# A change to a kernel

A Trainium2 kernel in raw Bass. Each change is traced through the code before it is run; then its result is given, and at the end why.

## The kernel

This version passes the check below. Parts that the changes do not touch are left out, as marked.

~~~python
from contextlib import ExitStack
import concourse.bass as bass
from concourse import mybir
F32 = mybir.dt.float32
BF16 = mybir.dt.bfloat16
I32 = mybir.dt.int32
ALU = mybir.AluOpType
ACT = mybir.ActivationFunctionType
# ... lines 9 to 16 stand in the diff
def build(nc, x, src, dst, attr, mlp_w, mlp_b, ew1, ew2, bn_g, bn_b,
          wr, w1s, b1s, w2s, b2s, w1p, b1p, w2p, b2p, out):
    N, D = x.shape
    E = src.shape[0]
    L = mlp_w.shape[0]
    X = wr.shape[1]
    F = w1s.shape[1]
    A = attr.shape[1]
    KD = D // P
    KF = F // P
    NT = -(-N // P)
    LAST = N - (NT - 1) * P
    NP = NT * P
    NC = -(-E // P)
    CB = -(-NC // P)
    COLS = CB * P
# ... lines 33 to 47 stand in the diff
        def sb(name, shape, dt=F32):
            return ctx.enter_context(nc.sbuf_tensor(name, shape, dt))
        def sem(name):
            return ctx.enter_context(nc.semaphore(name))
        bank = ctx.enter_context(nc.psum_tensor("bank", [P, 8, 512], F32))
        feat_t = sb("feat_t", [P, KD, NP])
        resid = sb("resid", [P, NT, D])
        ident = sb("ident", [P, P])
        iota_row = sb("iota_row", [P, P])
        dinv = sb("dinv", [P, NT])
        zero = sb("zero", [1, 512], BF16)
        ln_stats = sb("ln_stats", [P, NT, 6])
# ... lines 60 to 64 left out
        src_col = arena[:, 0:COLS].bitcast(I32)
        dst_col = arena[:, COLS:2 * COLS]
        attr_col = arena[:, 2 * COLS:(2 + A) * COLS].rearrange("p (c a) -> p c a", a=A)
        iota_bf = arena[:, (2 + A) * COLS:(2 + A) * COLS + P // 2].bitcast(BF16)
        SET = KD * F + KF * D
        sets = sb("sets", [P, 3 * SET])
# ... lines 71 to 74 left out
        staged = [0]
        def stage(n):
            staged[0] += n
            assert staged[0] <= 3 * SET
            return sets[:, staged[0] - n:staged[0]]
        dst_int = stage(COLS).bitcast(I32).rearrange("p (b e) -> p b e", b=CB)
        src_int = stage(COLS).bitcast(I32).rearrange("p (b e) -> p b e", b=CB)
# ... lines 82 to 89 stand in the diff
        tile_at = stage(NT)
        tile_at_end = stage(NT)
# ... lines 92 to 114 left out
        CG = 8
        RADIX = NT + 1
        row_out = sb("row_out", [P, 2, 4, D])
# ... lines 118 to 122 left out
        row0_scale = stage(NT)
        row0_shift = stage(NT)
# ... lines 125 to 127 left out
        plan_total = plan[:, 2 * NT:2 * NT + 1]
# ... lines 129 to 177 left out
        def turn_edges(pe, i):
# ... lines 179 to 182 left out
            pe.transpose(bank[:, i % 4, 0:P], of, ident[:]).then_inc(turned, 1)
# ... lines 184 to 193 left out
        def wait_past(engine, what, value):
            if not isinstance(value, int) or value > 0:
                engine.wait_ge(what, value)
        def tile_stats(dve, a, b, done):
            assert a % 7 == b % 7 == 0
            with dve.Fori(a // 7, b // 7) as i:
                for u in range(7):
                    dve.bn_stats(tile(ln_stats, i * 7 + u), tile(resid, i * 7 + u)).then_inc(done, 1)
        def tile(ap, t):
            return ap[:, ds(t, 1), :].rearrange("p a s -> p (a s)")
        def nodes(t, n=1):
            return ds(t * P, n * P)
        def gated(engine):
            engine.sem_inc(gate, 1)
# ... lines 208 to 218 left out
            def turn(self, pe, t, s):
                pe.wait_ge(self.ready, t + 1)
                pe.wait_ge(self.placed, t + 1)
                for k in range(KD):
                    mm = pe.transpose(bank[:, self.banks + s, k * P:(k + 1) * P], normed[:, s, k * P:(k + 1) * P],
                                      ident[:])
                mm.then_inc(self.turned, 1)
# ... lines 226 to 230 left out
        def tile_pairs(engine, body, rest=0):
# ... lines 232 to 239 left out
        with nc.Block() as block:
# ... lines 241 to 279 left out
            def _(dve):
# ... lines 281 to 314 left out
                dve.tensor_scalar(hi_half, hi_i, 0.5, None, ALU.add).then_inc(step_in, 1)
# ... lines 316 to 324 left out
                dve.tensor_scalar(ln_std[:], ln_mv[:, :, 1], EPS, None, ALU.add).then_inc(root_in, 1)
# ... lines 326 to 329 left out
                dve.sem_inc(first_norm.placed, 2)
# ... lines 331 to 354 left out
            def _(act):
# ... lines 356 to 359 left out
                def count(t, s):
# ... lines 361 to 367 left out
                    last.then_inc(step_ready, 1)
# ... lines 369 to 372 left out
            def _(pe):
# ... lines 374 to 377 left out
                pe.sem_inc(counted, 2)
                pe.sem_inc(first_norm.turned, 2)
# ... lines 380 to 382 left out
                def count(t, s):
                    if not isinstance(t, int) or t < NT:
                        first_norm.turn(pe, t, s)
                    for h in range(2):
# ... lines 387 to 389 left out
                        for c in range(CG):
                            mm = pe.matmul(bank[:, 4, 0:RADIX] if h == 0 else bank[:, 7, 0:NT], hot_lo[h][:, c, :],
                                           step_hi[:, c, 0:RADIX] if h == 0 else hot_hi[:, c, 0:NT],
                                           start=False, stop=False)
                        mm.then_inc(counted, 1)
                tile_pairs(pe, count, COUNT_STEPS - NT)
# ... lines 396 to 409 stand in the diff
        def in_fours(engine, body):
            def four(v):
                for s in range(4):
# ... lines 413 to 418 stand in the diff
                with nc.allow_non_contiguous_dma(reason="a few hundred parameters"):
# ... lines 420 to 435 stand in the diff
                def link(ins):
# ... lines 437 to 451 stand in the diff
                dve.wait_ge(reduce_out, 1)
                dve.tensor_scalar(first_c, bounds_all[:, 0:NT], -1.0, float(COLS), ALU.mult, ALU.add)
# ... lines 454 to 481 left out
                link(dve.tensor_tensor(total[:, 3:4], total[:, 2:3], total[:, 1:2], ALU.subtract))
                dve.tensor_scalar(plan_total, total[0:1, 3:4], 1.0 / GG, None, ALU.mult)
# ... lines 484 to 499 stand in the diff
                    turn_edges(pe, i)
        room = [0]
        def graph(n):
# ... lines 503 to 517 stand in the diff
        bn_std = sb("bn_std", [P, KD])
        bn_inv = sb("bn_inv", [P, KD])
# ... lines 520 to 537 stand in the diff
        sum_placed = sem("sum_placed")
        mixed = sem("mixed")
        mixed_taken = sem("mixed_taken")
        attr_kept = sem("attr_kept")
# ... lines 542 to 544 left out
        stats2_v = sem("stats2_v")
# ... lines 546 to 548 left out
        row_turned = sem("row_turned")
        row_taken = sem("row_taken")
        rows_stored = [sem(f"rows_stored{i}") for i in range(4)]
# ... lines 552 to 556 left out
        def in_blocks(engine, body):
            def four(v):
                for s in range(4):
                    body(v * 4 + s, s, BT, v)
            loop(engine, NB // 4, four)
            body(NB - 1, 0, 1, NB // 4)
        def counter(engine, name):
            r = engine.alloc_register(name)
            engine.reg_mov(r, 0)
            return r
        MAX_ALL = L * NT * MAXG
        with nc.Block() as block:
            @block.sync
            def _(sp):
                def load(l):
# ... lines 572 to 615 stand in the diff
                g = counter(act, "act_group")
                col = counter(act, "act_column")
# ... lines 618 to 630 stand in the diff
                        act.wait_ge(sum_turned, q + 1)
                        act.activation(summed[:, 0:width], tile(bank, t % 2)[:, 0:width], ACT.Copy,
# ... lines 633 to 641 stand in the diff
                        for k in range(KD):
                            last = act.activation(feat_t[:, k, nodes(t)], bank[:, 3, k * P:(k + 1) * P], ACT.Relu,
                                                  bias=layer_b[:, ds(l, 1), k])
                        last.then_inc(mixed_taken, 1)
# ... lines 646 to 649 left out
                    def tile_steps(t, past):
# ... lines 651 to 655 left out
                        if past >= 1:
                            take(t - 1)
# ... lines 658 to 664 stand in the diff
                    relu(NT - 2)
                    take(NT - 1)
                    relu(NT - 1)
# ... lines 668 to 680 stand in the diff
            @block.vector
            def _(dve):
                g = counter(dve, "dve_group")
                col = counter(dve, "dve_column")
                CHAIN = 4
                def layer(l, first, final):
# ... lines 687 to 704 stand in the diff
                        q = l * NT + t
# ... lines 706 to 712 stand in the diff
                            last = dve.bn_stats(bn_rec[:, k, ds(t, 1), :].rearrange("p a s -> p (a s)"),
                                                feat_t[:, k, ds(t * P, n)])
# ... lines 715 to 735 left out
                    def link(ins):
                        links[0] += 1
                        ins.then_inc(stats_v, 1)
# ... lines 739 to 741 left out
                    for k in range(KD):
                        last = dve.bn_aggr(bn_mv[:, k, :], bn_rec[:, k, :, :].rearrange("p t s -> p (t s)"))
                    link(last)
                    dve.tensor_scalar(bn_var[:], bn_mv[:, :, 1], EPS, None, ALU.add).then_inc(var_ready, 1)
                    dve.wait_ge(std_ready, l + 1)
                    link(dve.reciprocal(bn_inv[:], bn_std[:]))
                    link(dve.tensor_tensor(bn_scale[:], bn_inv[:], tile(layer_g, l), ALU.mult))
                    assert links[0] == CHAIN
# ... lines 750 to 774 stand in the diff
            @block.tensor
# ... lines 776 to 799 stand in the diff
                    def turn(t):
                        q = l * NT + t
                        pe.wait_ge(attr_kept, q + 1)
                        pe.wait_ge(sum_taken, q + 3)
# ... lines 804 to 810 stand in the diff
                            pe.wait_ge(sum_placed, q + 2)
# ... lines 812 to 816 left out
                        for k in range(KD):
                            pe.matmul(o, mix_w[:, KD + k, c], summed_t[:, k, :], start=False, stop=False)
# ... lines 819 to 837 stand in the diff
                    pe.wait_ge(mix_made, l + 1)
                    gated(pe)
                    with pe.Fori(1, NT) as t:
                        tile_steps(t, 1)
                    pe.matmul(into(NT), zero[:, 0:P], zero[:, 0:width], start=False, stop=True).then_inc(chunk_end, 1)
# ... lines 843 to 845 left out
                    for i in range(NB):
                        pe.wait_ge(applied, l * NB + i + 1)
                        for t in range(i * BT, min(i * BT + BT, NT), 2):
                            pe.wait_ge(row_taken, l * NPAIR + t // 2 + 1)
                            for u in range(min(2, NT - t)):
                                for k in range(KD):
# ... lines 852 to 858 stand in the diff
        route_w = sb("route_w", [P, KD, X])
# ... lines 860 to 883 left out
        with nc.Block() as block:
# ... lines 885 to 896 left out
            def _(dve):
                dve.wait_ge(stats2_v, NT)
                for t in range(NT):
                    last = dve.bn_aggr(ln_mv[:, t, :], ln_stats[:, t, :])
                last.then_inc(stats2_v, 1)
                dve.wait_ge(stats2_v, NT + 1)
                dve.tensor_scalar(ln_std[:], ln_mv[:, :, 1], EPS, None, ALU.add).then_inc(var2_ready, 1)
                dve.wait_ge(std2_ready, 1)
                dve.reciprocal(ln_rstd[:], ln_std[:]).then_inc(stats2_v, 1)
                dve.wait_ge(stats2_v, NT + 2)
                dve.scalar_tensor_tensor(ln_shift[:], ln_mv[:, :, 0], -1.0, ln_rstd[:], ALU.mult, ALU.mult)\
                    .then_inc(ln_ready, 1)
                dve.sem_inc(second_norm.placed, 2)
# ... lines 910 to 924 left out
            def _(act):
                act.wait_ge(var2_ready, 1)
                act.activation(ln_std[:], ln_std[:], ACT.Sqrt).then_inc(std2_ready, 1)
                act.wait_ge(ln_ready, 2)
                tile_pairs(act, lambda t, s: second_norm.normalise(act, t, s))
            @block.tensor
            def _(pe):
                pe.wait_ge(bias1_in, 32)
                pe.transpose(bank[:, 2, 0:(X + 1) * KF], bias1_rows[0:(X + 1) * KF, :],
                             ident[0:(X + 1) * KF, 0:(X + 1) * KF]).then_inc(bias1_turned, 1)
                pe.wait_ge(route_w_in, 16)
                pe.sem_inc(second_norm.turned, 2)
                LAG = 2
                def logits(i):
                    nt = min(4, NT - i * 4)
                    pe.wait_ge(second_norm.placed, i * 4 + nt + 2)
# ... lines 941 to 945 left out
                    mm.then_inc(logits_ready, 1)
# ... lines 947 to 964 left out
                mm.then_inc(logits_done, 1)
# ... lines 966 to 980 left out
        before = room(P // 2).bitcast(BF16)
# ... lines 982 to 990 left out
            def _(pool):
                imp = dict(allow_small_or_imprecise_dtypes=True)
                pool.iota(order, [[-1, X]], X, 0, **imp).then_inc(route_c, 1)
                pool.iota(node_no, [[P, NT]], 0, 1, **imp).then_inc(route_c, 1)
                pool.memset(ones_b, 1.0).then_inc(route_c, 1)
                pool.wait_ge(route_c, 3)
                pool.affine_select(out=before, in_=ones_b, compare_op=ALU.is_gt, fill=0.0, base=0,
                                   pattern=[[1, P]], channel_multiplier=-1).then_inc(route_c, 1)
            @block.scalar
            def _(act):
                act.wait_ge(shifted, 1)
                act.activation(prob, prob2, ACT.Exp).then_inc(powers, 1)
            @block.tensor
            def _(pe):
                pe.wait_ge(picked, 1)
                pe.wait_ge(route_c, 4)
                pe.matmul(bank[:, 5, 0:NT * X], before, picks_b, start=True, stop=True)
                pe.matmul(bank[:, 6, 0:NT * X], ones_b, picks_b, start=True, stop=True).then_inc(ranked, 1)
# ... lines 1009 to 1080 left out
        turned_rows = mix_w[:, :, :].rearrange("p (s k) n -> p s k n", s=2)
# ... lines 1082 to 1171 left out
            def _(act):
                act.sem_inc(shared.hidden_ready, 4)
                with act.Fori(0, NS1) as b:
                    shared.scalar(act, b, shared_bias, TB)
# ... lines 1176 to 1197 left out
            def _(pe):
                pe.sem_inc(shared.down_done, KF)
                with pe.Fori(0, NS1) as b:
                    shared.tensor(pe, b, 2, lambda k: feat_t[:, k, nodes(b * TB, TB)], TB)
# ... lines 1202 to 1210 left out
        def experts(engine, name, body, before=None, after=None):
# ... lines 1212 to 1258 left out
            def _(act):
                def body(e, s, at):
                    routed.scalar(act, at, lambda c: bias1[:, ds(e * KF + c, 1)], TB)
                act.sem_inc(routed.hidden_ready, 4)
                experts(act, "act_blocks", body)
# ... lines 1264 to 1282 left out
                def turn(at):
                    pe.wait_ge(rows_in, at * 16 + 16)
                    pe.wait_ge(rows_placed, at + 1)
                    for k in range(KD):
                        for u in range(TB):
                            mm = pe.transpose(bank[:, 6, (k * TB + u) * P:(k * TB + u + 1) * P],
                                              block_in[:, u, k * P:(k + 1) * P], ident[:])
                    mm.then_inc(rows_turned, 1)
# ... lines 1291 to 1317 left out
            def _(sp):
                def store(t, u, i, p):
                    sp.wait_ge(added, t + 1)
                    gated(sp)
                    sp.dma_start(out[ds(t * P, p), :], tile(resid, t)[0:p, :]).then_inc(stored[u], 16)
                fours(sp, store)
                sp.wait_ge(stored[0], 16 * (NT // 4 + 1))
                for u in range(1, 4):
                    sp.wait_ge(stored[u], 16 * (NT // 4))
# ... lines 1327 to 1351 left out
                def add(t, u, i):
                    dve.wait_ge(fetched_in[u], i * 32 + 32)
                    for w in range(2):
                        dve.scalar_tensor_tensor(tile(resid, t), fetched[:, w, u, :], tile(weight_of, t)[:, w:w + 1],
                                                 tile(resid, t), ALU.mult, ALU.add)\
                            .then_inc([half_added, added][w], 1)
                        if w == 0:
                            dve.wait_ge(half_added, t + 1)
# ... lines 1360 to 1369 left out
            def _(pe):
                with pe.Fori(NS1, NS) as b:
                    shared.tensor(pe, b, 2, lambda k: feat_t[:, k, nodes(b * TB, TB)], TB)
                shared.tensor(pe, NS, 2, lambda k: feat_t[:, k, nodes(NT - 1)], 1)
# ... lines 1374 to 1376 left out
_OUTS = [((6250, 256), 'float32')]
# ... lines 1378 to 1393 left out
    got = tuple(r.results[0][f"out_{i}_dram"] for i in range(len(_OUTS)))
    return got[0]
~~~

## The check

Each version is built for the chip and then run in the instruction-level simulator with its race detector on. The run must end, and the outputs must be finite and agree with the reference within bounds. A version can fail by a data race, a semaphore race, a deadlock, NaN or inf, wrong values, a read of memory that it has not written, or a refusal by the build. The simulator fills memory that was never written with NaN and refuses most reads of bytes that still belong to an earlier tile. The race detector takes semaphore waits and drains, with what follows from them, as order. Queue order serves between TensorE's matmuls and transposes, except in the row-tile case below; on another engine it does not order a compute instruction's write after an earlier compute instruction's read, whatever the distance. It also counts as data races, when nothing orders them, two engines on one PSUM bank and 32-partition quadrant, reads included; two matmuls from different row tiles of one tiling mode into one bank and quadrant; and two Pool instructions in which different Q7 cores both read or both write the same 16 partitions, the cores being counted from each operand's start partition. A wait on an engine's compute instruction covers its earlier compute instructions. Most reads of SBUF or PSUM bytes last written under another tensor's name are refused, padding included.

## Change 1, to the kernel above

~~~diff
--- before.py
+++ after.py
@@ -9,8 +9,10 @@
 AX_X = mybir.AxisListType.X
 ds = bass.ds
 P = 128
-K = 8
-GG = 2
+K = 4
+GG = 4
+R = 4
+PARTS = 3
 MINS = 1
 EPS = 1e-5
 FAR = 1000000
@@ -33,15 +35,17 @@
     FULLC = E // P
     REST = E - FULLC * P
     MAXG = -(-NC // K) + GG + 1
-    W0 = D + 1
+    HW = PARTS * D
+    W0 = HW + 2
+    AP3 = PARTS * A
     TB = 2
     TOK = TB * P
     EACH = -(-N // TOK)
     MAXB = 2 * N // TOK + X
     assert KD == 2 and NC + K * (MINS + GG + 1) < COLS and REST > 0 and L >= 3
     assert (NT - 1) % 4 == 0 and NT * X <= 512
-    rows0 = nc.dram_tensor("rows0", (NP, W0), F32).ap()
-    rows = nc.dram_tensor("rows", (NP, D), F32).ap()
+    rows0 = nc.dram_tensor("rows0", (NP, W0), BF16).ap()
+    rows = nc.dram_tensor("rows", (NP, HW), BF16).ap()
     expert_in = nc.dram_tensor("expert_in", ((MAXB + 1) * TOK, D), F32).ap()
     expert_out = nc.dram_tensor("expert_out", (MAXB * TOK, D), F32).ap()
     with ExitStack() as ctx:
@@ -82,8 +86,8 @@
         dst_f = stage(COLS).rearrange("p (b e) -> p b e", b=CB)
         src_f = stage(COLS).rearrange("p (b e) -> p b e", b=CB)
         dst_ii = stage(COLS).bitcast(I32)
-        row0_out = sets[:, 0:4 * 4 * (W0 + 3)].rearrange("p (s t d) -> p s t d", s=4, t=4)
-        assert staged[0] >= 4 * 4 * (W0 + 3)
+        row0_out = sets[:, 0:2 * 4 * W0 // 2].bitcast(BF16).rearrange("p (s t d) -> p s t d", s=2, t=4)
+        assert staged[0] >= 2 * 4 * W0 // 2
         attr_in = stage(COLS * A).rearrange("p (b e a) -> p b e a", b=CB, a=A)
         c_lo = stage(CB)
         c_hi = stage(CB)
@@ -396,14 +400,17 @@
                 pe.matmul(bank[:, 4, 0:RADIX], zero[:, 0:P], zero[:, 0:RADIX], start=False, stop=True)
                 pe.matmul(bank[:, 7, 0:NT], zero[:, 0:P], zero[:, 0:NT], start=False, stop=True).then_inc(counted, 1)
         mix_w = sb("mix_w", [P, 2 * KD, D])
-        edge_w = sb("edge_w", [P, KD, A])
+        edge_w = sb("edge_w", [P, KD, PARTS, A])
         layer_b = sb("layer_b", [P, L, KD])
         layer_g = sb("layer_g", [P, L, KD])
         layer_s = sb("layer_s", [P, L, KD])
         chunk_end = sem("chunk_end")
-        row0_a = sem("row0_a")
         row0_v = sem("row0_v")
-        row0_stored = [sem(f"row0_stored{i}") for i in range(4)]
+        row0_hi = sem("row0_hi")
+        row0_rest = sem("row0_rest")
+        row0_mid = sem("row0_mid")
+        row0_lo = sem("row0_lo")
+        row0_stored = [sem(f"row0_stored{i}") for i in range(2)]
         params_in = sem("params_in")
         edge_w_zero = sem("edge_w_zero")
         plan_v = sem("plan_v")
@@ -413,6 +420,8 @@
                     body(v * 4 + s, s, 4, v)
             loop(engine, NT // 16, four)
             body(NT // 4, 0, 1, NT // 16)
+        NR0 = -(-NT // 4)
+        row0_f = row_out
         with nc.Block() as block:
             @block.sync
             def _(sp):
@@ -420,16 +429,16 @@
                     sp.dma_start(layer_b[:], mlp_b.rearrange("l (k p) -> p l k", p=P)).then_inc(params_in, 16)
                     sp.dma_start(layer_g[:], bn_g.rearrange("l (k p) -> p l k", p=P)).then_inc(params_in, 16)
                     sp.dma_start(layer_s[:], bn_b.rearrange("l (k p) -> p l k", p=P)).then_inc(params_in, 16)
-                def store(i, s, nt, v):
-                    sp.wait_ge(row0_v, i + 1)
-                    sp.wait_ge(row0_a, i + 1)
-                    gated(sp)
-                    sp.dma_start(rows0[nodes(i * 4, nt), :].rearrange("(t p) d -> p t d", p=P),
-                                 row0_out[:, s, 0:nt, 0:W0]).then_inc(row0_stored[s], 16)
-                in_fours(sp, store)
+                for i in range(NR0):
+                    nt = min(4, NT - i * 4)
+                    sp.wait_ge(row0_hi, i + 1)
+                    sp.wait_ge(row0_mid, i + 1)
+                    sp.wait_ge(row0_lo, i + 1)
+                    sp.dma_start(rows0[i * 4 * P:(i * 4 + nt) * P, :].rearrange("(t p) d -> p t d", p=P),
+                                 row0_out[:, i % 2, 0:nt, :]).then_inc(row0_stored[i % 2], 16)
                 sp.wait_ge(params_in, 48)
-                for s in range(4):
-                    sp.wait_ge(row0_stored[s], 16 * (NT // 16 + (s == 0)))
+                for s in range(2):
+                    sp.wait_ge(row0_stored[s], 16 * ((NR0 + 1 - s) // 2))
             @block.vector
             def _(dve):
                 n = [0]
@@ -437,15 +446,28 @@
                     n[0] += 1
                     ins.then_inc(plan_v, 1)
                     dve.wait_ge(plan_v, n[0])
-                def scale(i, s, nt, v):
-                    wait_past(dve, row0_stored[s], v * 16)
-                    for u in range(2, nt):
-                        dve.tensor_scalar(row0_out[:, s, u, 0:D], tile(resid, i * 4 + u),
-                                          row0_scale[:, ds(i * 4 + u, 1)], row0_shift[:, ds(i * 4 + u, 1)],
-                                          ALU.mult, ALU.add)
-                    dve.tensor_copy(row0_out[:, s, 0:nt, D:W0], dinv[:, ds(i * 4, nt)].unsqueeze(2))\
-                        .then_inc(row0_v, 1)
-                in_fours(dve, scale)
+                def whole(i):
+                    if i >= 2:
+                        dve.wait_ge(row0_lo, i - 1)
+                        dve.wait_ge(row0_mid, i - 1)
+                    for u in range(min(4, NT - i * 4)):
+                        t = i * 4 + u
+                        last = dve.tensor_scalar(row0_f[:, i % 2, u, :], resid[:, t, :], row0_scale[:, t:t + 1],
+                                                 row0_shift[:, t:t + 1], ALU.mult, ALU.add)
+                    last.then_inc(row0_v, 1)
+                def rest(i):
+                    nt = min(4, NT - i * 4)
+                    dve.wait_ge(row0_v, i + 1)
+                    dve.wait_ge(row0_hi, i + 1)
+                    dve.tensor_copy(row0_out[:, i % 2, 0:nt, HW:W0].bitcast(F32),
+                                    dinv[:, i * 4:i * 4 + nt].unsqueeze(2))
+                    dve.tensor_tensor(row0_f[:, i % 2, 0:nt, :], row0_f[:, i % 2, 0:nt, :],
+                                      row0_out[:, i % 2, 0:nt, 0:D], ALU.subtract).then_inc(row0_rest, 1)
+                whole(0)
+                for i in range(NR0):
+                    if i + 1 < NR0:
+                        whole(i + 1)
+                    rest(i)
                 dve.memset(edge_w[:], 0.0).then_inc(edge_w_zero, 1)
                 for i in range(2 * CB, len(TURNS)):
                     place_edges(dve, i)
@@ -484,16 +506,31 @@
                 dve.tensor_scalar(plan_first, start_g[0:1, :], float(K), None, ALU.mult)
             @block.scalar
             def _(act):
-                def scale(i, s, nt, v):
-                    wait_past(act, row0_stored[s], v * 16)
-                    if not isinstance(v, int):
-                        gated(act)
-                    for u in range(min(nt, 2)):
-                        last = act.activation(row0_out[:, s, u, 0:D], tile(resid, i * 4 + u), ACT.Identity,
-                                              bias=row0_shift[:, ds(i * 4 + u, 1)],
-                                              scale=row0_scale[:, ds(i * 4 + u, 1)])
-                    last.then_inc(row0_a, 1)
-                in_fours(act, scale)
+                def high(i):
+                    if i >= 2:
+                        act.wait_ge(row0_stored[i % 2], 16 * (i // 2))
+                    for u in range(min(4, NT - i * 4)):
+                        t = i * 4 + u
+                        last = act.activation(row0_out[:, i % 2, u, 0:D], resid[:, t, :], ACT.Identity,
+                                              bias=row0_shift[:, t:t + 1], scale=row0_scale[:, t:t + 1])
+                    last.then_inc(row0_hi, 1)
+                def middle(i):
+                    nt = min(4, NT - i * 4)
+                    act.wait_ge(row0_rest, i + 1)
+                    act.activation(row0_out[:, i % 2, 0:nt, D:2 * D], row0_f[:, i % 2, 0:nt, :], ACT.Copy)\
+                        .then_inc(row0_mid, 1)
+                high(0)
+                for i in range(NR0):
+                    if i + 1 < NR0:
+                        high(i + 1)
+                    middle(i)
+            @block.gpsimd
+            def _(pool):
+                for i in range(NR0):
+                    nt = min(4, NT - i * 4)
+                    pool.wait_ge(row0_mid, i + 1)
+                    pool.tensor_tensor(row0_out[:, i % 2, 0:nt, 2 * D:HW], row0_f[:, i % 2, 0:nt, :],
+                                       row0_out[:, i % 2, 0:nt, D:2 * D], ALU.subtract).then_inc(row0_lo, 1)
             @block.tensor
             def _(pe):
                 for i in range(2 * CB, len(TURNS)):
@@ -503,15 +540,18 @@
             room[0] += n
             assert room[0] <= 3 * SET
             return sets[:, room[0] - n:room[0]]
-        got = graph(K * 264).rearrange("p (j d) -> p j d", j=K)
-        hot = graph(K * P).rearrange("p (j n) -> p j n", j=K)
-        hot_2 = graph(K * P).rearrange("p (j n) -> p j n", j=K)
-        index = sb("index", [P, K], I32)
-        summed = sb("summed", [P, D + 1 + A])
-        edge_sum = sb("edge_sum", [P, NT, A])
+        GW = W0 + AP3 + 2
+        got = graph(R * K * GW // 2).bitcast(BF16).rearrange("p (j d) -> p j d", d=GW)
+        hot = graph(R * K * P // 2).bitcast(BF16).rearrange("p (j n) -> p j n", n=P)
+        hot_2 = graph(R * K * P // 2).bitcast(BF16).rearrange("p (j n) -> p j n", n=P)
+        attr_rest = graph(2 * K * A).rearrange("p (s j a) -> p s j a", s=2, a=A)
+        row_rest = graph(4 * 2 * D).rearrange("p (s t d) -> p s t d", s=4, t=2)
+        index = sb("index", [P, R * K], I32)
+        summed = sb("summed", [P, D + AP3])
+        edge_sum = sb("edge_sum", [P, NT, AP3])
         summed_t = sb("summed_t", [P, KD, P])
-        edge_sum_t = sb("edge_sum_t", [A, P])
-        edge_mix = sb("edge_mix", [A, D])
+        edge_sum_t = sb("edge_sum_t", [AP3, P])
+        edge_mix = sb("edge_mix", [AP3, D])
         bn_rec = graph(KD * NT * 6).rearrange("p (k t s) -> p k t s", k=KD, s=6)
         bn_mv = sb("bn_mv", [P, KD, 2])
         bn_var = sb("bn_var", [P, KD])
@@ -520,18 +560,26 @@
         bn_scale = sb("bn_scale", [P, KD])
         bn_prod = sb("bn_prod", [P, KD])
         bn_shift = sb("bn_shift", [P, KD])
-        new_rows = graph(4 * 4 * D).rearrange("p (s t d) -> p s t d", s=4, t=4)
+        new_rows = sets[:, 0:4 * 4 * HW // 2].bitcast(BF16).rearrange("p (s t d) -> p s t d", s=4, t=4)
+        assert 4 * 4 * HW // 2 <= R * K * GW // 2
         BT = 4
         NB = NT // BT + 1
         NPAIR = NT // 2 + 1
-        WA = W0 + A
+        WA = D + AP3
         layer_in = sem("layer_in")
         mix_ready = sem("mix_ready")
         mix_made = sem("mix_made")
         index_ready = sem("index_ready")
-        gathered = [sem(f"gathered{j}") for j in range(K)]
+        gathered = [sem(f"gathered{r}") for r in range(R)]
+        landed = sem("landed")
         hot_in = sem("hot_in")
-        chunk_done = sem("chunk_done")
+        attr_v = sem("attr_v")
+        group_done = sem("group_done")
+        rows_v = sem("rows_v")
+        rows_hi = sem("rows_hi")
+        rows_rest = sem("rows_rest")
+        rows_mid = sem("rows_mid")
+        rows_lo = sem("rows_lo")
         sum_done = sem("sum_done")
         sum_taken = sem("sum_taken")
         sum_turned = sem("sum_turned")
@@ -572,44 +620,63 @@
                     with nc.allow_non_contiguous_dma(reason="the edge weights by features: 4 columns"):
                         sp.dma_start(mix_w[:], mlp_w[ds(l, 1), :, :].rearrange("a (k p) n -> p (a k) n", p=P))\
                             .then_inc(layer_in, 16)
-                        sp.dma_start(edge_w[:, 0, A - 1:A], ew1[ds(l, 1), :, :].rearrange("a b p -> p (a b)"))\
-                            .then_inc(layer_in, 16)
-                        sp.dma_start(edge_w[:, 1, 0:A - 1], ew2[ds(l, 1), :, :].rearrange("a j p -> p (a j)"))\
-                            .then_inc(layer_in, 16)
+                        for part in range(PARTS):
+                            sp.dma_start(edge_w[:, 0, part, A - 1:A], ew1[ds(l, 1), :, :].rearrange("a b p -> p (a b)"))\
+                                .then_inc(layer_in, 16)
+                            sp.dma_start(edge_w[:, 1, part, 0:A - 1], ew2[ds(l, 1), :, :].rearrange("a j p -> p (a j)"))\
+                                .then_inc(layer_in, 16)
+                quad = counter(sp, "sp_quad")
+                steps = sp.value_load(plan_total, min_val=1, max_val=NT * MAXG)
                 def layer(l, first, final):
+                    with sp.Fori(0, steps):
+                        now = sp.snap(quad, min_val=0, max_val=MAX_ALL)
+                        for r in range(R):
+                            sp.wait_ge(gathered[r], now * (16 * K) + 16 * K)
+                            sp.sem_inc(landed, 1)
+                        sp.reg_add(quad, quad, 1)
                     if final:
                         return
                     sp.wait_ge(mixed, (l + 1) * NT + 1)
                     gated(sp)
                     load(l + 1)
-                    def store(i, s, nt, v):
-                        sp.wait_ge(row_taken, l * NPAIR + i * (BT // 2) + (nt + 1) // 2 + 4)
+                    for i in range(NB):
+                        nt = min(BT, NT - i * BT)
+                        sp.wait_ge(rows_lo, l * NPAIR + i * (BT // 2) + (nt + 1) // 2 + 4)
                         gated(sp)
-                        sp.dma_start(rows[nodes(i * BT, nt), :].rearrange("(t p) d -> p t d", p=P),
-                                     new_rows[:, s, 0:nt, :]).then_inc(rows_stored[s], 16)
-                    in_blocks(sp, store)
+                        sp.dma_start(rows[i * BT * P:(i * BT + nt) * P, :].rearrange("(t p) d -> p t d", p=P),
+                                     new_rows[:, i % 4, 0:nt, :]).then_inc(rows_stored[i % 4], 16)
                 load(0)
                 in_layers(sp, layer)
             @block.gpsimd
             def _(pool):
-                g = counter(pool, "pool_group")
+                quad = counter(pool, "pool_quad")
                 steps = pool.value_load(plan_total, min_val=1, max_val=NT * MAXG)
                 def layer(l, first, final):
                     if not first:
                         for s in range(4):
                             pool.wait_ge(rows_stored[s], l * (16 * (NB // 4 + (s == 0))))
                         gated(pool)
-                    width = W0 if first else D
+                    width = W0 if first else HW
                     with pool.Fori(0, steps):
-                        for u in range(GG):
-                            now = pool.snap(g, min_val=0, max_val=MAX_ALL)
-                            for j in range(K):
-                                pool.wait_ge(index_ready, now * K + j + 1)
-                                gated(pool)
+                        now = pool.snap(quad, min_val=0, max_val=MAX_ALL)
+                        for r in range(R):
+                            pool.wait_ge(index_ready, now * R + (r + 1))
+                            gated(pool)
+                            for j in range(r * K, r * K + K):
                                 pool.indirect_dma_start(
                                     got[:, j, 0:width], None, rows0 if first else rows,
-                                    bass.IndirectOffsetOnAxis(ap=index[:, j:j + 1], axis=0)).then_inc(gathered[j], 16)
-                            pool.reg_add(g, g, 1)
+                                    bass.IndirectOffsetOnAxis(ap=index[:, j:j + 1], axis=0)).then_inc(gathered[r], 16)
+                        pool.reg_add(quad, quad, 1)
+                    if final:
+                        return
+                    for p in range(NPAIR):
+                        w = min(2, NT - p * 2)
+                        pool.wait_ge(rows_mid, l * NPAIR + p + 1)
+                        gated(pool)
+                        into = new_rows[:, p // 2 % 4, p % 2 * 2:p % 2 * 2 + w, :]
+                        pool.tensor_tensor(into[:, :, 2 * D:HW], row_rest[:, p % 4, 0:w, :], into[:, :, D:2 * D],
+                                           ALU.subtract).then_inc(rows_lo, 1)
+                pool.sem_inc(rows_lo, 4)
                 in_layers(pool, layer)
             @block.scalar
             def _(act):
@@ -618,13 +685,13 @@
                 def indices():
                     now = act.snap(g, min_val=0, max_val=MAX_ALL)
                     c = act.snap(col, min_val=0, max_val=COLS - K)
-                    for j in range(K):
-                        act.wait_ge(chunk_done, now * K + j + 1)
-                        act.activation(index[:, j:j + 1], src_col[:, ds(c + j, 1)], ACT.Copy).then_inc(index_ready, 1)
+                    act.wait_ge(group_done, now + 1)
+                    gated(act)
+                    act.activation(index[:, ds(now % R * K, K)], src_col[:, ds(c, K)], ACT.Copy).then_inc(index_ready, 1)
                     act.reg_add(g, g, 1)
                     act.reg_add(col, col, K)
                 def layer(l, first, final):
-                    width = W0 + A if first else D
+                    width = WA if first else D
                     def take(t):
                         q = l * NT + t
                         act.wait_ge(sum_done, q + 1)
@@ -633,9 +700,9 @@
                                        scale=dinv[:, ds(t, 1)]).then_inc(sum_taken, 1)
                         if first:
                             act.wait_ge(sum_taken, q + 3)
-                            act.activation(tile(edge_sum, t), summed[:, W0:WA], ACT.Copy).then_inc(attr_kept, 1)
+                            act.activation(tile(edge_sum, t), summed[:, D:WA], ACT.Copy).then_inc(attr_kept, 1)
                         else:
-                            act.activation(summed[:, W0:WA], tile(edge_sum, t), ACT.Copy).then_inc(attr_kept, 1)
+                            act.activation(summed[:, D:WA], tile(edge_sum, t), ACT.Copy).then_inc(attr_kept, 1)
                     def relu(t):
                         act.wait_ge(mixed, l * NT + t + 2)
                         gated(act)
@@ -658,7 +725,7 @@
                         indices()
                     tile_steps(0, 0)
                     act.wait_ge(mix_ready, l + 1)
-                    act.activation(edge_mix[:], bank[0:A, 4, 0:D], ACT.Copy).then_inc(mix_made, 1)
+                    act.activation(edge_mix[:], bank[0:AP3, 4, 0:D], ACT.Copy).then_inc(mix_made, 1)
                     tile_steps(1, 1)
                     with act.Fori(2, NT) as t:
                         tile_steps(t, 2)
@@ -668,13 +735,42 @@
                     act.wait_ge(var_ready, l + 1)
                     act.activation(bn_std[:], bn_var[:], ACT.Sqrt).then_inc(std_ready, 1)
                     act.wait_ge(coeffs, l + 1)
-                    def apply(i, s, nt, v):
+                    def apply(i):
+                        nt = min(BT, NT - i * BT)
                         for k in range(KD):
-                            span = feat_t[:, k, nodes(i * BT, nt)]
+                            span = feat_t[:, k, i * BT * P:(i * BT + nt) * P]
                             last = act.activation(span, span, ACT.Identity if final else ACT.Relu,
                                                   bias=bn_shift[:, k:k + 1], scale=bn_scale[:, k:k + 1])
                         last.then_inc(applied, 1)
-                    in_blocks(act, apply)
+                    def high(p):
+                        w = min(2, NT - p * 2)
+                        act.wait_ge(row_taken, l * NPAIR + p + 5)
+                        gated(act)
+                        if p % 2 == 0 and p // 2 >= 4:
+                            i = p // 2
+                            act.wait_ge(rows_stored[i % 4], l * (16 * (NB // 4 + (i % 4 == 0))) + i // 4 * 16)
+                            gated(act)
+                        act.activation(new_rows[:, p // 2 % 4, p % 2 * 2:p % 2 * 2 + w, 0:D], row_rest[:, p % 4, 0:w, :],
+                                       ACT.Copy).then_inc(rows_hi, 1)
+                    def middle(p):
+                        w = min(2, NT - p * 2)
+                        act.wait_ge(rows_rest, l * NPAIR + p + 1)
+                        gated(act)
+                        act.activation(new_rows[:, p // 2 % 4, p % 2 * 2:p % 2 * 2 + w, D:2 * D], row_rest[:, p % 4, 0:w, :],
+                                       ACT.Copy).then_inc(rows_mid, 1)
+                    if final:
+                        for i in range(NB):
+                            apply(i)
+                        return
+                    apply(0)
+                    apply(1)
+                    for p in range(NPAIR):
+                        if p % 2 == 0 and p // 2 + 2 < NB:
+                            apply(p // 2 + 2)
+                        high(p)
+                        if p:
+                            middle(p - 1)
+                    middle(NPAIR - 1)
                 act.sem_inc(sum_taken, 2)
                 act.sem_inc(mixed_taken, 1)
                 in_layers(act, layer)
@@ -687,18 +783,33 @@
                     def hots(t, shared):
                         now = dve.snap(g, min_val=0, max_val=MAX_ALL)
                         c = dve.snap(col, min_val=0, max_val=COLS - K)
+                        at = now % R * K
+                        dve.wait_ge(group_done, now + 1)
+                        gated(dve)
                         for j in range(K):
-                            dve.wait_ge(chunk_done, now * K + j + 1)
-                            ins = dve.tensor_scalar(hot[:, j, :], iota_row[:], dst_col[:, ds(c + j, 1)],
+                            ins = dve.tensor_scalar(tile(hot, at + j), iota_bf, dst_col[:, ds(c + j, 1)],
                                                     neg_base[:, ds(t, 1)], ALU.subtract, ALU.is_equal)
                             if shared:
-                                ins = dve.tensor_scalar(hot_2[:, j, :], iota_row[:], dst_col[:, ds(c + j, 1)],
+                                ins = dve.tensor_scalar(tile(hot_2, at + j), iota_bf, dst_col[:, ds(c + j, 1)],
                                                         neg_base_2[:, ds(t, 1)], ALU.subtract, ALU.is_equal)
-                            if first:
-                                dve.wait_ge(gathered[j], now * 16 + 16)
-                                ins = dve.tensor_scalar(got[:, j, W0:WA], tile(attr_col, c + j),
-                                                        got[:, j, D:W0], None, ALU.mult)
-                            ins.then_inc(hot_in, 1)
+                        if first:
+                            dve.wait_ge(landed, now + 1)
+                            gated(dve)
+                            here = got[:, ds(at, K), :]
+                            def attr_part(n):
+                                return here[:, :, W0 + n * A:W0 + n * A + A]
+                            def then(n, ins):
+                                ins.then_inc(attr_v, 1)
+                                dve.wait_ge(attr_v, now * 4 + n)
+                                gated(dve)
+                            then(1, dve.tensor_tensor(attr_rest[:, 0, :, :], attr_col[:, ds(c, K), :],
+                                                      here[:, :, HW:W0].bitcast(F32).to_broadcast([P, K, A]), ALU.mult))
+                            then(2, dve.tensor_copy(attr_part(0), attr_rest[:, 0, :, :]))
+                            then(3, dve.tensor_tensor(attr_rest[:, 1, :, :], attr_rest[:, 0, :, :], attr_part(0),
+                                                      ALU.subtract))
+                            then(4, dve.tensor_copy(attr_part(1), attr_rest[:, 1, :, :]))
+                            ins = dve.tensor_tensor(attr_part(2), attr_rest[:, 1, :, :], attr_part(1), ALU.subtract)
+                        ins.then_inc(hot_in, 1)
                         dve.reg_add(g, g, 1)
                         dve.reg_add(col, col, K)
                     def place(t):
@@ -706,7 +817,7 @@
                         dve.wait_ge(sum_turned, q + 2)
                         dve.wait_ge(mixed, q + 1)
                         dve.tensor_copy(summed_t[:], bank[:, 2, 0:D].rearrange("p (k n) -> p k n", k=KD))
-                        dve.tensor_copy(edge_sum_t[:], bank[0:A, 2, D:D + P]).then_inc(sum_placed, 1)
+                        dve.tensor_copy(edge_sum_t[:], bank[0:AP3, 2, D:D + P]).then_inc(sum_placed, 1)
                     def stats(t, n):
                         dve.wait_ge(mixed_taken, l * NT + t + 2)
                         for k in range(KD):
@@ -750,25 +861,44 @@
                     dve.tensor_tensor(bn_prod[:], bn_mv[:, :, 0], bn_scale[:], ALU.mult).then_inc(coeffs2, 1)
                     dve.wait_ge(coeffs2, l + 1)
                     dve.tensor_tensor(bn_shift[:], tile(layer_s, l), bn_prod[:], ALU.subtract).then_inc(coeffs, 1)
-                    def take(i, s, nt, v):
-                        if not final:
-                            wait_past(dve, rows_stored[s], l * (16 * (NB // 4 + (s == 0))) + v * 16)
-                        for u in range(0, nt, 2):
-                            t = i * BT + u
-                            w = min(2, nt - u)
-                            dve.wait_ge(row_turned, l * NPAIR + i * (BT // 2) + u // 2 + 1)
-                            turned_rows = bank[:, 4 + (2 * s + u // 2) % 4, 0:w * D].rearrange("p (t d) -> p t d", t=w)
-                            if final:
-                                here = resid[:, ds(t, w), :]
-                                dve.tensor_tensor(here, turned_rows, here, ALU.add).then_inc(row_taken, 1)
-                                dve.wait_ge(row_taken, l * NPAIR + i * (BT // 2) + u // 2 + 5)
-                                for v2 in range(w):
-                                    dve.bn_stats(tile(ln_stats, t + v2), tile(resid, t + v2)).then_inc(stats2_v, 1)
-                            else:
-                                dve.tensor_tensor(new_rows[:, s, u:u + w, :], turned_rows,
-                                                  dinv[:, ds(t, w)].unsqueeze(2).to_broadcast([P, w, D]), ALU.mult)\
-                                    .then_inc(row_taken, 1)
-                    in_blocks(dve, take)
+                    def turned_pair(p, w):
+                        dve.wait_ge(row_turned, l * NPAIR + p + 1)
+                        gated(dve)
+                        return bank[:, 4 + p % 4, 0:w * D].rearrange("p (t d) -> p t d", t=w)
+                    def whole(p):
+                        w = min(2, NT - p * 2)
+                        dve.wait_ge(rows_lo, l * NPAIR + p + 1)
+                        gated(dve)
+                        dve.tensor_tensor(row_rest[:, p % 4, 0:w, :], turned_pair(p, w),
+                                          dinv[:, p * 2:p * 2 + w].unsqueeze(2).to_broadcast([P, w, D]), ALU.mult)\
+                            .then_inc(row_taken, 1)
+                    def rest(p):
+                        w = min(2, NT - p * 2)
+                        dve.wait_ge(rows_hi, l * NPAIR + p + 1)
+                        gated(dve)
+                        dve.tensor_tensor(row_rest[:, p % 4, 0:w, :], row_rest[:, p % 4, 0:w, :],
+                                          new_rows[:, p // 2 % 4, p % 2 * 2:p % 2 * 2 + w, 0:D], ALU.subtract)\
+                            .then_inc(rows_rest, 1)
+                    def add_final(p):
+                        w = min(2, NT - p * 2)
+                        here = resid[:, p * 2:p * 2 + w, :]
+                        dve.tensor_tensor(here, turned_pair(p, w), here, ALU.add).then_inc(row_taken, 1)
+                    def final_stats(p):
+                        dve.wait_ge(row_taken, l * NPAIR + p + 5)
+                        for t in range(p * 2, min(p * 2 + 2, NT)):
+                            dve.bn_stats(ln_stats[:, t, :], resid[:, t, :]).then_inc(stats2_v, 1)
+                    if final:
+                        add_final(0)
+                        for p in range(NPAIR):
+                            if p + 1 < NPAIR:
+                                add_final(p + 1)
+                            final_stats(p)
+                        return
+                    whole(0)
+                    for p in range(NPAIR):
+                        if p + 1 < NPAIR:
+                            whole(p + 1)
+                        rest(p)
                 dve.sem_inc(row_taken, 4)
                 dve.sem_inc(sum_placed, 1)
                 in_layers(dve, layer)
@@ -776,24 +906,36 @@
             def _(pe):
                 g = counter(pe, "pe_group")
                 def layer(l, first, final):
-                    width = W0 + A if first else D
+                    width = WA if first else D
                     def into(t):
                         return tile(bank, t % 2)[:, 0:width]
                     def sums(t, last=False, more=()):
                         now = pe.snap(g, min_val=0, max_val=MAX_ALL)
+                        at = now % R * K
                         if last:
                             pe.wait_ge(sum_taken, l * NT + t + 2)
+                            gated(pe)
+                        pe.wait_ge(landed, now + 1)
+                        gated(pe)
+                        pe.wait_ge(hot_in, now + 1)
+                        gated(pe)
+                        def add(t, ones, j, start, stop):
+                            here = tile(got, at + j)
+                            for n in range(PARTS):
+                                mm = pe.matmul(tile(bank, t % 2)[:, 0:D], tile(ones, at + j), here[:, n * D:n * D + D],
+                                               start=start and n == 0, stop=stop and not first and n == PARTS - 1)
+                            if first:
+                                mm = pe.matmul(tile(bank, t % 2)[:, D:WA], tile(ones, at + j), here[:, W0:W0 + AP3],
+                                               start=False, stop=stop)
+                            return mm
                         for j in range(K):
-                            pe.wait_ge(gathered[j], now * 16 + 16)
-                            pe.wait_ge(hot_in, now * K + j + 1)
-                            mm = pe.matmul(into(t), hot[:, j, :], got[:, j, 0:width], start=False,
-                                           stop=last and j == K - 1)
-                            if last and j == K - 1:
-                                mm.then_inc(sum_done, 1)
+                            mm = add(t, hot, j, False, last and j == K - 1)
                             if last:
-                                mm = pe.matmul(into(t + 1), hot_2[:, j, :], got[:, j, 0:width], start=j == 0,
-                                               stop=False)
-                            mm.then_inc(chunk_done, 1)
+                                if j == K - 1:
+                                    mm.then_inc(sum_done, 1)
+                                mm = add(t + 1, hot_2, j, j == 0, False)
+                            if j == K - 1:
+                                mm.then_inc(group_done, 1)
                             if j in more:
                                 more[j]()
                         pe.reg_add(g, g, 1)
@@ -804,7 +946,7 @@
                         pe.wait_ge(sum_placed, q + 1)
                         for k in range(KD):
                             pe.transpose(bank[:, 2, k * P:(k + 1) * P], summed[:, k * P:(k + 1) * P], ident[:])
-                        pe.transpose(bank[0:A, 2, D:D + P], summed[:, W0:WA], ident[:]).then_inc(sum_turned, 1)
+                        pe.transpose(bank[0:AP3, 2, D:D + P], summed[:, D:WA], ident[:]).then_inc(sum_turned, 1)
                     def mix(t, f):
                         q = l * NT + t
                         if f == 0:
@@ -819,19 +961,19 @@
                         mm = pe.matmul(o, edge_mix[:, c], edge_sum_t[:], start=False, stop=True)
                         if f == KD - 1:
                             mm.then_inc(mixed, 1)
-                    pe.wait_ge(layer_in, (l + 1) * 48)
+                    pe.wait_ge(layer_in, (l + 1) * (16 + 32 * PARTS))
                     if not first:
                         pe.wait_ge(applied, l * NB)
                     pe.wait_ge(row_taken, l * NPAIR + 4)
                     for k in range(KD):
-                        mm = pe.matmul(bank[0:A, 4, 0:D], edge_w[:, k, :], mix_w[:, KD + k, :],
+                        mm = pe.matmul(bank[0:AP3, 4, 0:D], edge_w[:, k, :, :].rearrange("p n a -> p (n a)"), mix_w[:, KD + k, :],
                                        start=k == 0, stop=k == KD - 1)
                     mm.then_inc(mix_ready, 1)
                     def tile_steps(t, past):
                         n = pe.value_load(plan_groups[:, ds(t, 1)], min_val=MINS, max_val=MAXG)
                         with pe.Fori(0, n):
                             sums(t)
-                        sums(t, True, {0: lambda: turn(t - 1), 2: lambda: mix(t - 1, 0), 4: lambda: mix(t - 1, 1)}
+                        sums(t, True, {0: lambda: turn(t - 1), 2: lambda: mix(t - 1, 0), 3: lambda: mix(t - 1, 1)}
                              if past else ())
                     pe.matmul(into(0), zero[:, 0:P], zero[:, 0:width], start=True, stop=False)
                     tile_steps(0, 0)
@@ -852,7 +994,7 @@
                                     mm = pe.transpose(bank[:, 4 + t // 2 % 4, ds(u * D + k * P, P)],
                                                       feat_t[:, k, (t + u) * P:(t + u + 1) * P], ident[:])
                             mm.then_inc(row_turned, 1)
-                pe.sem_inc(chunk_done, K)
+                pe.sem_inc(group_done, R)
                 pe.sem_inc(sum_turned, 1)
                 pe.sem_inc(mixed, 1)
                 in_layers(pe, layer)
~~~

### Trace

1. The diff in order.
- Constants: K 8→4, GG 2→4, new R=4, PARTS=3.
- `rows0`, `rows` become BF16, widths W0=HW+2 and HW=3·D.
- `row0_out` becomes two BF16 slots in `sets`; `row0_f = row_out`.
- `edge_w` gains a PARTS axis.
- First rows are split by `whole`, `high`, `rest`, `middle` and a Pool subtraction, with `row0_v/hi/rest/mid/lo` and two `row0_stored`.
- `got`, `hot`, `hot_2`, `index` become rings of R·K columns; new `attr_rest`, `row_rest`; `new_rows` overlays `got`.
- SP counts `gathered[r]` into `landed`; `chunk_done` becomes `group_done`.
- `hots`, `indices`, `sums` work per group.
- The layer tail becomes a pair pipeline over `row_taken`, `rows_hi/rest/mid/lo`.
- `edge_sum`, `edge_sum_t`, `edge_mix` widen to AP3; the `layer_in` count changes; `mix` moves to j=3.

2. Shapes. The output shape gives N=6250, D=256, so NT=49, NPAIR=25, NB=13, NR0=13. HW=768, W0=770. `row0_out` takes 2·4·770/2=3080 words, less than the old 4·4·260=4160 at the same place. The f32 view at `HW:W0` starts at byte 1536 of a 1540-byte row, so it is 4-byte aligned. If A=4 (the load's note says 4 columns), AP3=12, GW=784, `got`=6272 words, and `new_rows`=6144 fits the new assertion.

3. Does `graph` overflow `sets`? New: 6272+1024+1024+32+2048+588=10988 words, against the old 2112+1024+1024+588+4096=8844. The limit is 12·F words. F is not printed; 8844 forces F≥768, and F=1024 gives 12288. The capacity cannot be formed exactly, so a small risk stays. Growth outside `sets` is about 1.6 KB, mostly `edge_sum`.

4. First-row pipeline, i=0,1,2. Vector runs whole(0), whole(1), rest(0), whole(2). Scalar runs high(0), high(1), middle(0), high(2). rest(0) needs `row0_hi` 1; middle(0) needs `row0_rest` 1; Pool needs `row0_mid` 1; then the store goes. whole(2) needs `row0_lo` and `row0_mid` at 1, so the readers of `row0_f` slot 0 are done. high(2) needs `row0_stored[0]` at 16. No cycle appears. At i=12, high waits 16·6 on slot 0, set by blocks 0,2,…,10. Final counts are (13+1)//2=7 and 13//2=6, matching the stores.

5. Could the `dinv` copy race with the store? It precedes the subtraction that increments `row0_rest`, and the store waits `row0_mid`, which follows that. The slot was free because `row0_hi` follows the earlier store's wait. The RAW on `row0_f` is closed by `dve.wait_ge(row0_v, i + 1)`.

6. The gather ring. `pe.sem_inc(group_done, R)` starts at 4, so `act.wait_ge(group_done, now + 1)` for group g means group g−4 is finished. Group 0 waits 1, group 3 waits 4, group 4 waits 5 and so needs group 0. Index columns `now % R * K` match Pool's `range(r * K, r * K + K)`, with number quad·R+r. Each quad puts 4·16=64 on `gathered[r]`; SP waits `now * 64 + 64`, all of it. The next quad's gathers on that semaphore need `index_ready`, then group_done, then `landed`, so no partial count can satisfy it. The Trainium skill's warning on two DMAs sharing a semaphore concerns a wait for less than everything in flight, which is not the case here. Since GG=R, `plan_total` steps of R groups cover the total.

7. `hots`. The ring slot is freed by the same wait. Can `attr_rest[:, 1]` be overwritten while the last subtraction of the previous group still reads it, since that one signals only `hot_in`? The next group's then(1) increments and waits `attr_v`, and a wait on an engine's compute instruction covers its earlier compute instructions; then(3) comes later. Closed. Slot 0's readers, then(2) and then(3), are waited directly. `attr_part(2)` is covered by `hot_in`, which PE awaits. `iota_bf` is an existing arena view; its writing lines are left out, but 0..127 are exact in bf16.

8. PSUM in `add`. Width D+12=268 stays in one bank. For t+1 only n=0 at j=0 starts; its clear covers the whole bank, so the edge matmul with start=False overwrites, as the Trainium skill's PSUM page states. For the current tile, bits were set by that earlier start or the opening zero matmul. Bank reuse: sum_taken ≥ l·NT+t+2 with initial 2 means tile t−1 was taken. The `turn` transpose of 12 columns writes `bank[0:AP3, 2, D:D + P]`, matching the readers. The three weight copies sum the three attribute parts.

9. Loads: 1+2·3=7 DMAs, 112 per layer, equal to `16 + 32 * PARTS`. `more` keys 0, 2, 3 are all below K=4. Neither `hots` nor `indices` of a group needs PE progress inside that group, so a mix at j=3 gets its placed sum.

10. Tail, p=0..4. `rows_lo` starts at 4, so whole(4) needs 5, pair 0's low part; middle(0) runs after high(1) and rest(0) precedes whole(4). PE's bank 4+p%4 is freed by `row_taken` as before. high(8), block 4, waits `l * 64 + 16` on slot 0: block 0's store, needing rows_lo for pairs 0 and 1, whose middles came at p=1 and p=2. The last SP wait is 24+1+4=29, all 25 pairs. Per layer slot 0 has 4 stores and the others 3, matching Pool's wait before the next gathers.

11. Does `new_rows` overwrite `got` in use? The first `high` needs `row_taken`, which needs PE's `row_turned`, which follows every sum; the gathers had landed. The next layer's gathers wait for all stores, and SP's wait on `rows_lo` carries the hi→rest→mid→lo chain. Later layers read only columns 0:768, which the gather rewrites. `row_rest` lies outside `new_rows`.

12. Operand rules: Pool touches only SBUF; bf16 outputs go to SBUF, not PSUM; both matmul operands are bf16. The raw halves of `dinv` move only by DMA and are read back as F32.

13. No fault is established. Open risks are F against 10988 words and unprinted plan lines that use K and GG. The riskiest new access is the `new_rows` overlay on `got`, closed by `act.wait_ge(row_taken, l * NPAIR + p + 5)` and Pool's `rows_stored` waits. The forecast is a pass.

Verdict before the run: it passes the check (chance of passing: 77 in 100).

### Result

The version produced NaN or inf.

~~~text
NonfiniteError: sets has 40 nan elements, 0.010146103896103896%
~~~

## Trying a fix

The message counts 40 NaN elements in a read of `sets`. Its percentage makes the whole 394240 elements, which is 128·4·770: one four-tile slot of `row0_out` read as BF16, as the store to `rows0` reads it. Columns `HW:W0` hold the fp32 words that `rest` copies from `dinv`. Read as two bf16 values, the low half of a finite word can have exponent bits all ones; nodes of equal degree likely share such a word. The BF16 declaration of `rows0` set this off, and step 12 passed over it. The transfer needs a type in which every element is finite. F32 gives that: a pair takes its exponent from its finite upper bf16, and `dinv` stays whole. The first layer's gather has the same slip; `rows` carries only true bf16 parts.

~~~diff
--- before.py
+++ after.py
@@ -45,5 +45,5 @@
     assert KD == 2 and NC + K * (MINS + GG + 1) < COLS and REST > 0 and L >= 3
     assert (NT - 1) % 4 == 0 and NT * X <= 512
-    rows0 = nc.dram_tensor("rows0", (NP, W0), BF16).ap()
+    rows0 = nc.dram_tensor("rows0", (NP, W0 // 2), F32).ap()
     rows = nc.dram_tensor("rows", (NP, HW), BF16).ap()
     expert_in = nc.dram_tensor("expert_in", ((MAXB + 1) * TOK, D), F32).ap()
@@ -436,5 +436,5 @@
                     sp.wait_ge(row0_lo, i + 1)
                     sp.dma_start(rows0[i * 4 * P:(i * 4 + nt) * P, :].rearrange("(t p) d -> p t d", p=P),
-                                 row0_out[:, i % 2, 0:nt, :]).then_inc(row0_stored[i % 2], 16)
+                                 row0_out[:, i % 2, 0:nt, :].bitcast(F32)).then_inc(row0_stored[i % 2], 16)
                 sp.wait_ge(params_in, 48)
                 for s in range(2):
@@ -665,5 +665,6 @@
                             for j in range(r * K, r * K + K):
                                 pool.indirect_dma_start(
-                                    got[:, j, 0:width], None, rows0 if first else rows,
+                                    got[:, j, 0:width].bitcast(F32) if first else got[:, j, 0:width],
+                                    None, rows0 if first else rows,
                                     bass.IndirectOffsetOnAxis(ap=index[:, j:j + 1], axis=0)).then_inc(gathered[r], 16)
                         pool.reg_add(quad, quad, 1)
~~~

Both transfers move the same 1540 bytes per row, now as 385 fp32 elements, none of which is NaN when the bf16 parts and `dinv` are finite. Strides 770 and, for A=4, 784 are even, so the casts divide evenly. Semaphore counts and space totals stay. The cast of a strided slice is already used at `HW:W0`. The remaining risk is a later fault in the gather ring or the layer tail, which this early stop kept from running. Chance of passing: 82 in 100.

The patched version passed the check.

The run confirms that with `rows0`, the store and the first layer's gather typed as F32 the check passes; nothing was run on a chip, and none of the three hunks was run alone. The operand that the message counts is the store's source in `sets`, `row0_out[:, i % 2, 0:nt, :]`, which is BF16 by its own bitcast; the declaration of `rows0`, which the try blames, types only the other side of that transfer. The patch only quiets the check: the same 1540 bytes per row reach the same places, with no wait added. It gives up no overlap and no part of the split. The shared bit pattern among nodes of equal degree remains a guess.

## Why change 1 failed

The deciding rule comes from the message: a float operand that a DMA copy reads is refused when it holds NaN. Before the change `rows0` and `row0_out` were F32, so `dinv` was moved as whole words. No value was wrong: the matmuls take columns 0:768 and `W0:W0 + AP3`. Only the checker objects: the Trainium skill's DMA page has the default descriptor op as memcpy and casts only between different dtypes.

The trace in hindsight. Step 12 met the place and passed it: "The raw halves of `dinv` move only by DMA and are read back as F32." It assumed that a DMA's operand is not looked at as numbers. Step 2 tested the same f32 view only for 4-byte alignment.

The check lists NaN or inf as a failure apart from the rule that the outputs be finite, and the code prints `rows0` as BF16 and a store whose source is the whole bf16 width 0:W0. Asking what a bf16 reading of the low half of an f32 can be would have shown the risk: 254 of the 65536 patterns are NaN and two are inf, set against thousands of `dinv` values. The bf16 gather `got[:, j, 0:width]` from `rows0` carried the same exposure; the patched version mends both together, so no run shows whether the gather alone would have been refused.

Step 13 named the space in `sets` and the unprinted plan lines as the open risks and the `new_rows` overlay as the riskiest access; none of them was what failed. The recounted figures of steps 2, 3, 9 and 10 hold: 3080, 10988, 8844, 112 per layer and 29.

To carry over. When a change packs f32 bits into a bf16 buffer, list every instruction, DMAs included, that reads those columns under the bf16 type: half of a finite f32 can be a bf16 NaN, and this simulator refuses it even in a copy.
